# A change to a kernel

A Trainium2 kernel in raw Bass. Each change is traced through the code before it is run; then its result is given, and at the end why.

## The inputs

The reference program's inputs, by name, type and shape:

~~~text
L0_attn_hidden: float32 [8, 1024, 128]
L0_attn_w_norm_in: float32 [128]
L0_attn_w_in_proj: float32 [128, 1544]
L0_attn_conv_w: float32 [256, 1, 4]
L0_attn_conv_b: float32 [256]
L0_attn_w_dt: float32 [8, 256]
L0_attn_b_dt: float32 [256]
L0_attn_A_log: float32 [8]
L0_attn_D: float32 [8]
L0_attn_w_norm_out: float32 [256]
L0_attn_w_out_proj: float32 [256, 128]
L0_ffn_Wg: float32 [128, 8]
L0_ffn_W1: float32 [8, 128, 256]
L0_ffn_b1: float32 [8, 256]
L0_ffn_W2: float32 [8, 256, 128]
L0_ffn_b2: float32 [8, 128]
~~~

## The kernel

This version passes the check below. Parts that the changes do not touch are left out, as marked.

~~~python
from contextlib import ExitStack
import numpy as np
import concourse.bass as bass
from concourse import mybir
ALU = mybir.AluOpType
ACT = mybir.ActivationFunctionType
F32 = mybir.dt.float32
F32R = mybir.dt.float32r
BF16 = mybir.dt.bfloat16
AX = mybir.AxisListType.X
P = 128
BATCH, SEQ, D = 8, 1024, 128
TOK = BATCH * SEQ
TILES = TOK // P
TG = 4
GT = TG * P
GROUPS = TOK // GT
GB = SEQ // GT
DI, NH, HD, NS, KC = 256, 8, 32, 64, 4
NP = NH // 2
HH = NH // 2
SLOTS = 4
NB = DI // P
O_X, O_B, O_C, O_DT = DI, 2 * DI, 2 * DI + NH * NS, 2 * DI + 2 * NH * NS
PROJ = O_DT + NH
WCOLS = O_DT + DI
# ... lines 27 to 30 left out
NE, FH = 8, 256
# ... lines 32 to 35 left out
        self.sem, self.per = nc.alloc_semaphore(name), per
    def of(self, idx, k=None):
        return idx * self.per + (self.per if k is None else k)
def due(idx):
    return not isinstance(idx, int) or idx >= 0
def apart(eng, idx):
    if not isinstance(idx, int):
# ... lines 43 to 45 left out
def build(nc, hidden, w_norm_in, w_in, conv_w, conv_b, w_dt, b_dt, a_log, d_skip, w_norm_out, w_out,
          wg, w1, b1, w2, b2, out):
    xall = nc.alloc_sbuf_tensor("xall", [P, TILES, D], F32)
    banks = [nc.alloc_psum_tensor(f"bank{i}", [P, 512], F32) for i in range(8)]
    with ExitStack() as front_buffers:
        att = attention(nc, front_buffers, xall, banks, hidden, w_norm_in, w_in, conv_w, conv_b, w_dt, b_dt, a_log,
                        d_skip, w_norm_out, w_out)
    with ExitStack() as expert_buffers:
        moe = experts(nc, expert_buffers, xall, banks, att, wg, w1, b1, w2, b2, out)
# ... lines 55 to 75 left out
def static(a, n):
    return slice(a, a + n)
def dynamic(a, n):
    return bass.ds(a, n)
def col(i, w=P):
    return slice(i * w, (i + 1) * w)
def attention(nc, buffers, xall, banks, hidden, w_norm_in, w_in, conv_w, conv_b, w_dt, b_dt, a_log,
              d_skip, w_norm_out, w_out):
    def keep(name, shape, dt=F32):
        return nc.alloc_sbuf_tensor(name, shape, dt)
    def sb(name, shape, dt=F32):
        return buffers.enter_context(nc.sbuf_tensor(name, shape, dt))
    def sig(name, per=1):
        return Signal(nc, name, per)
    PE, DVE, SE, PL = nc.tensor, nc.vector, nc.scalar, nc.gpsimd
    ident = keep("ident", [P, P])
    ones = keep("ones", [P, P])
    zeros = keep("zeros", [P, 1])
    neghalf = keep("neghalf", [P, TG])
    rank = keep("rank", [P, TG, NE])
    sel_a = keep("sel_a", [P, NH], BF16)
    rows1 = keep("rows1", [P, NH, GT], BF16)
    sel_e = keep("sel_e", [P, NB, P], BF16)
    dcol = keep("dcol", [P, NB])
    wo = keep("wo", [P, NB, D])
    s1 = keep("ln1_scale", [P, TILES])
    nb1 = keep("ln1_shift", [P, TILES])
    parts = keep("parts", [P, 2, GT], BF16)
    edec = keep("edec", [P, 2, NB, P])
    tdec = keep("tdec", [P, 2, NP])
    m_flat = keep("m", [P, 2 * NH * P])
    mg_flat = keep("mg", [P, 2 * NH * P])
    m = m_flat[:].rearrange("p (b h l) -> p b h l", b=2, h=NH)
    mg = mg_flat[:].rearrange("p (b h l) -> p b h l", b=2, h=NH)
# ... lines 110 to 117 stand in the diff
    ysq = keep("ysq", [P, 2, NB, P])
    ysum = keep("ysum", [P, 2, P])
    og = keep("og", [P, 2, TG, D + 2])
    pt = keep("pt", [P, 4, TG])
# ... lines 122 to 132 stand in the diff
    st6 = sb("st6", [P, TG, 6])
    mv = sb("mv", [P, TG, 2])
    lnt = sb("lnt", [P, 6, TG])
    thi = sb("thi", [P, GT], F32R)
    tlo = sb("tlo", [P, GT], F32R)
    dtv = sb("dtv", [P, NB, GT])
    dta = sb("dta", [P, NB, GT])
    cs = sb("cs", [NH, GT])
    mid = sb("mid", [NH, GT], BF16)
    xraw = sb("xraw", [P, 2, NB, KC - 1 + GT])
    xsig = sb("xsig", [P, NB, GT])
    zsig = sb("zsig", [P, NB, GT])
    wraw, wf = m_flat[:, 0:PROJ], mg_flat[:, 0:WCOLS]
    wdt_rows, wdt_in_t = m_flat[0:NH, PROJ:PROJ + DI], m_flat[0:NH, PROJ + DI:PROJ + DI + P]
    wo_raw = mg_flat[:, WCOLS:WCOLS + NB * D].rearrange("p (n d) -> p n d", n=NB)
    hsum = sb("hsum", [P, NB, NH])
# ... lines 149 to 154 left out
    alog = sb("alog", [NH, 1])
    ascale = sb("ascale", [NH, 1])
# ... lines 157 to 162 left out
    const_step = sig("pool_constants_built", 1)
# ... lines 164 to 166 left out
    cleared = sig("buffers_cleared", 1)
    ln_stats = sig("ln_stats_ready", 2 * TG)
    coef_step = sig("ln1_coefficient_steps", 10)
    h_ready = sig("h_ready", TG)
    fr_done = sig("front_products_done", 16)
    thi_ready = sig("thi_ready")
    tlo_ready = sig("tlo_ready")
    dtv_ready = sig("dtv_ready", NB)
    dta_ready = sig("softplus_tail_ready", 4)
    dtr_ready = sig("softplus_ready")
    scan_ready = sig("log_decay_scanned", TG)
    rows_ready = [nc.alloc_semaphore(f"log_decay_rows_ready{u}") for u in range(2)]
    part_ready = sig("log_decay_parts_ready", 5)
    xraw_ready = sig("xraw_ready", NB)
    hist_ready = sig("conv_history_ready")
    conv_step = sig("conv_steps", NB * KC + 1)
# ... lines 183 to 190 stand in the diff
    zt_ready = sig("zt_ready")
# ... lines 192 to 198 stand in the diff
    ss_done = sig("state_products_done")
    e_ready = sig("decay_rows_ready", 3)
    m_ready = sig("decays_ready", 2)
    btok_ready = sig("btok_ready")
    xtok_ready = sig("xtok_ready")
    ysq_ready = sig("ysq_ready")
    ysum_ready = sig("y_squares_summed")
    og_ready = sig("og_ready")
    mm_ready = sig("decays_masked", 2)
    xw_ready = sig("xw_ready", 2)
    dec_ready = sig("state_decayed")
    y4_ready = sig("y_gated")
    mg_ready = sig("scores_decayed", 2)
    state_ready = sig("state_ready", 2)
    y_step = sig("y_steps", 4)
    post_pool1 = sig("post_rms", 2)
    xn_ready = sig("xn_ready", TG)
    post_dve1 = sig("post_stats", 3 * TG)
    post_pool2 = sig("post_ln2", 2)
    centred = sig("post_centred", TG)
    x2_ready = sig("x2_ready", TG)
    def fr_uses(f, g):
# ... lines 221 to 227 stand in the diff
                seq.append((("xtr", n // SLOTS), xtok_ready, g * TG + n // SLOTS, 1))
            seq.append(((key,), s, f, k) if f is not None else None)
        return seq
    FRONT = [["h", "dt0", "dt1", "x0"], ["x1", "b0", "b1", "b2"], ["b3", "a", "z0", "z1"], ["c0", "c1", "c2", "c3"]]
    BLOCK = {"dt0": O_DT, "dt1": O_DT + P, "x0": O_X, "x1": O_X + P, "z0": 0, "z1": P}
    BLOCK.update({f"b{j}": O_B + j * P for j in range(NP)})
    BLOCK.update({f"c{j}": O_C + j * P for j in range(NP)})
    FR_INDEX = {k: n for n, k in enumerate(sum(FRONT, []))}
    class Front:
        def __init__(self, g, f, before):
            self.seq, self.before = fr_uses(f, g), before
            self.at = {u[0]: n for n, u in enumerate(self.seq) if u}
        def bank(self, *key):
            return banks[self.at[key] % 2]
        def free(self, eng, *key):
            both = self.before + self.seq
# ... lines 244 to 249 left out
    def load_all(sp):
# ... lines 251 to 265 left out
        for n in range(NB):
            for q in range(P // HD):
                hh = n * (P // HD) + q
                sp.dma_start(dcol[q * HD:(q + 1) * HD, n:n + 1],
                             d_skip[hh:hh + 1].rearrange("(h o) -> h o", o=1).to_broadcast([HD, 1]), **small
# ... lines 271 to 273 left out
    V_LOADS = (6 + NH) * 16
    CONST_IDENT = 3
    def pool_identity(pl):
        PL.memset(neghalf[:], -0.5).then_inc(const_step.sem, 1)
        PL.memset(ident[:], 0.0).then_inc(const_step.sem, 1)
        pl.wait_ge(const_step.sem, 2)
        PL.affine_select(out=ident[:], in_=ident[:], compare_op=ALU.not_equal, fill=1.0, base=0,
                         pattern=[[-1, P]], channel_multiplier=1).then_inc(const_step.sem, 1)
        pl.wait_ge(const_step.sem, CONST_IDENT)
    def pool_selectors(pl):
        PL.memset(sel_a[:], 0.0).then_inc(const_step.sem, 1)
        done = CONST_IDENT + 1
        for k in range(PARTS):
            pl.wait_ge(const_step.sem, done)
            PL.affine_select(out=sel_a[:], in_=sel_a[:], compare_op=ALU.not_equal, fill=1.0, base=-32 * k,
                             pattern=[[-1, NH]], channel_multiplier=1).then_inc(const_step.sem, 1)
            done += 1
        assert done == CONST_HEADS
        for buf in (hsum, sel_e, parts):
            PL.memset(buf[:], 0.0).then_inc(const_step.sem, 1)
            done += 1
        pl.wait_ge(const_step.sem, done)
        for n in range(NB):
            for q in range(P // HD):
                PL.memset(hsum[q * HD:(q + 1) * HD, n, n * 4 + q:n * 4 + q + 1], 1.0).then_inc(const_step.sem, 1)
                done += 1
        for k in range(PARTS):
            pl.wait_ge(const_step.sem, done)
            PL.affine_select(out=parts[:], in_=parts[:], compare_op=ALU.not_equal, fill=1.0, base=-32 * k - NH,
                             pattern=[[0, 2], [0, GT]], channel_multiplier=1).then_inc(const_step.sem, 1)
            for n in range(NB):
                v = sel_e[:, n, :].rearrange("p (q d) -> p q d", d=HD)
                PL.affine_select(out=v, in_=v, compare_op=ALU.not_equal, fill=1.0, base=-32 * k - 4 * n,
                                 pattern=[[-1, P // HD], [0, HD]], channel_multiplier=1).then_inc(const_step.sem, 1)
            done += 1 + NB
        assert done == CONSTS
# ... lines 310 to 316 stand in the diff
    def dve_row_constants(dve, u):
        dve.wait_ge(const_step.sem, CONST_HEADS)
# ... lines 319 to 325 stand in the diff
    def dve_prepare(dve):
        dve.wait_ge(w_loaded, W_LOADS)
        DVE.tensor_scalar(wf[:, 0:O_DT], wraw[:, 0:O_DT], wn_in[:, 0:1], None, ALU.mult).then_inc(prep.sem, 1)
        dve.wait_ge(prep_pe.sem, 1)
        DVE.tensor_copy(wdt_in_t, banks[7][0:NH, 0:P]).then_inc(prep.sem, 1)
        dve.wait_ge(prep_act.sem, 1)
        DVE.tensor_tensor(wlo[:, 0:O_DT], wf[:, 0:O_DT], whi[:, 0:O_DT].bitcast(F32), ALU.subtract
                          ).then_inc(prep.sem, 1)
        dve.wait_ge(prep_pe.sem, 2)
        DVE.tensor_scalar(wf[:, O_DT:WCOLS], banks[6][:, 0:DI], wn_in[:, 0:1], None, ALU.mult
                          ).then_inc(prep.sem, 1)
        dve.wait_ge(prep_act.sem, 2)
        DVE.tensor_tensor(wlo[:, O_DT:WCOLS], wf[:, O_DT:WCOLS], whi[:, O_DT:WCOLS].bitcast(F32), ALU.subtract
                          ).then_inc(prep.sem, 1)
    def dve_prepare_small(dve):
        dve.wait_ge(v_loaded, V_LOADS)
# ... lines 342 to 345 left out
        DVE.tensor_scalar(ascale[:], alog[:], -1.0 / HD, None, ALU.mult).then_inc(prep.sem, 1)
    def pe_prepare(pe):
        pe.wait_ge(const_step.sem, CONST_IDENT)
        pe.wait_ge(w_loaded, W_LOADS)
        PE.transpose(banks[7][0:NH, 0:P], wraw[:, O_DT:PROJ], ident[:]).then_inc(prep_pe.sem, 1)
        pe.wait_ge(prep.sem, 2)
        PE.matmul(banks[6][:, 0:DI], wdt_in_t, wdt_rows, start=True, stop=True).then_inc(prep_pe.sem, 1)
    def act_prepare(act):
        act.wait_ge(prep.sem, 1)
        SE.activation(whi[:, 0:O_DT], wf[:, 0:O_DT], ACT.Copy).then_inc(prep_act.sem, 1)
# ... lines 356 to 358 left out
        SE.activation(whi[:, O_DT:WCOLS], wf[:, O_DT:WCOLS], ACT.Copy).then_inc(prep_act.sem, 1)
        act.wait_ge(v_loaded, V_LOADS)
        SE.activation(alog[:], alog[:], ACT.Exp).then_inc(prep_act.sem, 1)
# ... lines 362 to 406 left out
    def act_h(act, f, par, dyn):
# ... lines 408 to 410 left out
        for i in range(TG):
            x = xall[:, dyn(f * TG + i, 1), :].rearrange("p o d -> p (o d)")
            SE.activation(h[:, par, i, :], x, ACT.Identity, scale=lnt[:, 0, i:i + 1], bias=lnt[:, 1, i:i + 1]
                          ).then_inc(h_ready.sem, 1)
    def pe_front(pe, f, par, fr, i, slot):
        key = FRONT[i][slot]
        bank = fr.bank(key)
        fr.free(pe, key)
        if key == "h":
            pe.wait_ge(h_ready.sem, h_ready.of(f))
            for i in range(TG):
                mm = PE.transpose(bank[:, col(i)], h[:, par, i, :], ident[:])
        elif key == "a":
            if isinstance(f, int) and f == 0:
                pe.wait_ge(const_step.sem, CONSTS)
            pe.wait_ge(dtr_ready.sem, dtr_ready.of(f))
            for n in range(NB):
                mm = PE.matmul(bank[0:NH, :], hsum[:, n, :], dtv[:, n, :], start=n == 0, stop=n == NB - 1)
        else:
            if key == "dt0":
                pe.wait_ge(thi_ready.sem, thi_ready.of(f))
                pe.wait_ge(tlo_ready.sem, tlo_ready.of(f))
                if isinstance(f, int) and f == 0:
                    pe.wait_ge(prep.sem, PREP_PROJ)
            w = slice(BLOCK[key], BLOCK[key] + P)
            PE.matmul(bank[:], whi[:, w], thi[:], start=True, stop=False)
            PE.matmul(bank[:], whi[:, w], tlo[:], start=False, stop=False)
            mm = PE.matmul(bank[:], wlo[:, w], thi[:], start=False, stop=True)
        mm.then_inc(fr_done.sem, 1)
    def fdone(f, key):
        return fr_done.of(f, FR_INDEX[key] + 1)
    def act_front(act, f, par, fr, i, slot):
        key = FRONT[i][slot]
        if key == "h":
# ... lines 445 to 447 left out
            SE.activation(thi[:], fr.bank("h")[:], ACT.Copy).then_inc(thi_ready.sem, 1)
        if key in ("dt0", "dt1"):
# ... lines 450 to 453 left out
            SE.activation(dta[:, n, :], fr.bank(key)[:], ACT.Abs, bias=bdt[:, n:n + 1]).then_inc(dta_ready.sem, 1)
        if key in ("x0", "x1"):
# ... lines 456 to 458 left out
                if due(f - 1):
                    act.wait_ge(hist_ready.sem, hist_ready.of(f - 1))
                if due(f - 2):
                    act.wait_ge(conv_step.sem, conv_step.of(f - 2))
            SE.activation(xraw[:, par, n, KC - 1:], fr.bank(key)[:], ACT.Copy).then_inc(xraw_ready.sem, 1)
            act.wait_ge(dta_ready.sem, dta_ready.of(f, 2 + n))
            if n == 0:
                SE.activation(dta[:], dta[:], ACT.Exp, scale=-1.0).then_inc(dta_ready.sem, 1)
            else:
                SE.activation(dta[:], dta[:], ACT.Ln, bias=1.0).then_inc(dta_ready.sem, 1)
        if key in ("b0", "b1", "b2", "b3"):
            j = int(key[1])
            act.wait_ge(fr_done.sem, fdone(f, key))
            if j == 0 and due(f - 2):
                act.wait_ge(btr_done.sem, btr_done.of((f - 2) * TG + TG - 1))
                act.wait_ge(gg_done.sem, gg_done.of((f - 2) * TG + TG - 1))
# ... lines 475 to 485 stand in the diff
            if n == 0 and due(f - 2):
                act.wait_ge(y4_ready.sem, y4_ready.of((f - 2) * TG + TG - 1))
            SE.activation(zt[par][:, n, :], fr.bank(key)[:], ACT.Copy).then_inc(z_ready.sem, 1)
    def act_x_sigmoid(act, f, par, step):
        if step == 0:
            act.wait_ge(conv_step.sem, conv_step.of(f))
            if due(f - 1):
                act.wait_ge(xt_ready.sem, xt_ready.of(f - 1))
            SE.activation(xsig[:], xt[par][:], ACT.Exp, scale=-1.0).then_inc(xsig_step.sem, 1)
        if step == 1:
            act.wait_ge(xsig_step.sem, xsig_step.of(f, 1))
            SE.activation(xsig[:], xsig[:], ACT.Ln, bias=1.0).then_inc(xsig_step.sem, 1)
        if step == 2:
            act.wait_ge(xsig_step.sem, xsig_step.of(f, 2))
            SE.activation(xsig[:], xsig[:], ACT.Exp, scale=-1.0).then_inc(xsig_step.sem, 1)
    def act_z_sigmoid(act, f, par, step):
        if step == 0:
            act.wait_ge(z_ready.sem, z_ready.of(f))
            if due(f - 1):
                act.wait_ge(zt_ready.sem, zt_ready.of(f - 1))
            SE.activation(zsig[:], zt[par][:], ACT.Exp, scale=-1.0).then_inc(zsig_step.sem, 1)
        if step == 1:
            act.wait_ge(zheld.sem, zheld.of(f))
            SE.activation(zsig[:], zsig[:], ACT.Ln, bias=1.0).then_inc(zsig_step.sem, 1)
# ... lines 510 to 520 stand in the diff
                dve.wait_ge(xraw_ready.sem, xraw_ready.of(f, n + 1))
                src = xraw[:, par, n, k:k + GT]
                if k == 0:
                    DVE.tensor_scalar(xt[par][:, n, :], src, cw[:, n, 0:1], cb[:, n:n + 1], ALU.mult, ALU.add
                                      ).then_inc(conv_step.sem, 1)
                else:
                    dve.wait_ge(conv_step.sem, conv_step.of(f, (k - 1) * NB + n + 1))
                    DVE.scalar_tensor_tensor(out=xt[par][:, n, :], in0=src, scalar=cw[:, n, k:k + 1],
                                             in1=xt[par][:, n, :], op0=ALU.mult, op1=ALU.add
                                             ).then_inc(conv_step.sem, 1)
    def dve_front(dve, f, par, fr, i, slot):
        key = FRONT[i][slot]
        pr = lambda k: parts[32 * k:32 * k + NH, par, :]
        if key == "h":
            dve.wait_ge(thi_ready.sem, thi_ready.of(f))
            if due(f - 1):
                dve.wait_ge(fr_done.sem, fr_done.of(f - 1, 16))
            DVE.tensor_tensor(tlo[:], fr.bank("h")[:], thi[:].bitcast(F32), ALU.subtract).then_inc(tlo_ready.sem, 1)
        if key in ("dt0", "dt1"):
# ... lines 540 to 543 left out
            DVE.tensor_scalar(dtv[:, n, :], fr.bank(key)[:], bdt[:, n:n + 1], 0.0, ALU.add, ALU.max
                              ).then_inc(dtv_ready.sem, 1)
        if key == "x1":
            dve.wait_ge(hist_ready.sem, hist_ready.of(f))
            if isinstance(f, int) and f == 0:
# ... lines 549 to 556 left out
        if key == "a":
            dve.wait_ge(fr_done.sem, fdone(f, "a"))
            if due(f - 1):
                dve.wait_ge(part_ready.sem, part_ready.of(f - 1))
            for i in range(TG):
                DVE.tensor_tensor_scan(cs[:, col(i)], ones[0:NH, :], fr.bank("a")[0:NH, col(i)], 0.0,
                                       ALU.mult, ALU.add).then_inc(scan_ready.sem, 1)
        if key == "z0":
            if isinstance(f, int) and f == 0:
                dve.wait_ge(const_step.sem, CONSTS)
            dve.wait_ge(scan_ready.sem, scan_ready.of(f))
            if due(f - 2):
                dve.wait_ge(ee_done.sem, ee_done.of((f - 2) * TG + TG - 1))
            DVE.tensor_scalar(pr(0), cs[:], ascale[:, 0:1], None, ALU.mult).then_inc(part_ready.sem, 1)
            dve.wait_ge(part_ready.sem, part_ready.of(f, 1))
            DVE.scalar_tensor_tensor(out=cs[:], in0=cs[:], scalar=ascale[:, 0:1], in1=pr(0),
# ... lines 573 to 583 stand in the diff
            dve.wait_ge(part_ready.sem, part_ready.of(f, 2))
            DVE.tensor_copy(mid[:], cs[:]).then_inc(part_ready.sem, 1)
            DVE.tensor_copy(pr(1), cs[:]).then_inc(part_ready.sem, 1)
            dve.wait_ge(part_ready.sem, part_ready.of(f, 3))
            DVE.tensor_tensor(pr(2), cs[:], mid[:], ALU.subtract).then_inc(part_ready.sem, 1)
        if key == "c3":
            dve.wait_ge(xsig_step.sem, xsig_step.of(f))
            DVE.tensor_tensor(xt[par][:], xsig[:], xt[par][:], ALU.mult).then_inc(xt_ready.sem, 1)
    def pool_silu_z(pl, g, par):
        pl.wait_ge(zsig_step.sem, zsig_step.of(g))
        apart(pl, g)
        PL.tensor_tensor(zt[par][:], zsig[:], zt[par][:], ALU.mult).then_inc(zt_ready.sem, 1)
    def pool_history(pl, f, par, first_of_batch):
        if due(f - 2):
            pl.wait_ge(conv_step.sem, conv_step.of(f - 2))
        if first_of_batch:
            apart(pl, f)
            PL.memset(xraw[:, par, :, 0:KC - 1], 0.0).then_inc(hist_ready.sem, 1)
        else:
            if due(f - 1):
                pl.wait_ge(xraw_ready.sem, xraw_ready.of(f - 1))
            apart(pl, f)
            PL.tensor_copy(xraw[:, par, :, 0:KC - 1], xraw[:, 1 - par, :, GT:GT + KC - 1]
                           ).then_inc(hist_ready.sem, 1)
    def pool_softplus(pl, f):
        pl.wait_ge(dta_ready.sem, dta_ready.of(f))
        pl.wait_ge(dtv_ready.sem, dtv_ready.of(f))
        apart(pl, f)
        PL.tensor_tensor(dtv[:], dtv[:], dta[:], ALU.add).then_inc(dtr_ready.sem, 1)
    def pe_decays(pe, t, i, g, par, seq):
        c = col(i)
        if i == 0:
            pe.wait_ge(part_ready.sem, part_ready.of(g))
            pe.wait_ge(rows_ready[par], 16 * PARTS * (seq + 1))
# ... lines 618 to 637 stand in the diff
            pe.wait_ge(xt_ready.sem, xt_ready.of(g))
        fr.free(pe, "xtr", i)
        for n in range(NB):
            mm = PE.transpose(fr.bank("xtr", i)[:, col(n)], xt[par][:, n, c], ident[:])
        mm.then_inc(xtr_done.sem, 1)
        if due(t - 1):
            pe.wait_ge(state_ready.sem, state_ready.of(t - 1))
        for j in range(NP):
            mm = PE.transpose(banks[7][:, col(j)], bt[par][:, j, c], ident[:])
        mm.then_inc(btr_done.sem, 1)
        if due(t - 1):
            pe.wait_ge(y_step.sem, y_step.of(t - 1, 3))
        for n in range(NB):
            PE.matmul(banks[6][:, col(n)], sel_e[:, n, :], parts[:, par, c], start=True, stop=True,
                      skip_group_check=True)
        last = parts[:, par, i * P + P - 1:i * P + P]
        PE.matmul(banks[6][:, DI:DI + NH], last.to_broadcast([P, P]), sel_a[:], start=True, stop=True,
                  skip_group_check=True).then_inc(ee_done.sem, 1)
    def pe_out_tile(pe, t, tp, last=False):
        pe.wait_ge(y4_ready.sem, y4_ready.of(t))
        pe.wait_ge(ysum_ready.sem, ysum_ready.of(t))
        if last:
            pe.wait_ge(state_ready.sem, state_ready.of(t))
        else:
            pe.wait_ge(btok_ready.sem, btok_ready.of(t + 1))
        bank = banks[7]
        for n in range(NB):
            PE.matmul(bank[:, 0:D], y4[:, tp, n, :], wo[:, n, :], start=n == 0, stop=n == NB - 1)
        PE.matmul(bank[:, D:2 * D], ysum[:, tp, :], ones[:], start=True, stop=True).then_inc(oo_done.sem, 1)
    def pe_y(pe, t, i, g, par, tp, first_tile):
# ... lines 668 to 685 stand in the diff
        pe.wait_ge(xw_ready.sem, xw_ready.of(t))
# ... lines 687 to 694 stand in the diff
        for hf in range(2):
            act.wait_ge(dd_done.sem, dd_done.of(t, hf + 1))
            if hf == 0 and due(t - 2):
                act.wait_ge(mg_ready.sem, mg_ready.of(t - 2))
                act.wait_ge(xw_ready.sem, xw_ready.of(t - 2))
            SE.activation(m[:, tp, hf * HH:(hf + 1) * HH, :], banks[2 + hf][:].rearrange("p (h l) -> p h l", l=P),
                          ACT.Exp).then_inc(m_ready.sem, 1)
    def act_turned(act, t, i, tp, fr):
        act.wait_ge(xtr_done.sem, xtr_done.of(t))
        if due(t - 2):
            act.wait_ge(yy_done.sem, yy_done.of(t - 2))
            act.wait_ge(xw_ready.sem, xw_ready.of(t - 2))
        SE.activation(xtok[:, tp, :], fr.bank("xtr", i)[:, 0:DI], ACT.Copy).then_inc(xtok_ready.sem, 1)
        act.wait_ge(btr_done.sem, btr_done.of(t))
        if due(t - 2):
            act.wait_ge(ss_done.sem, ss_done.of(t - 2))
        SE.activation(btok[:, tp, :], banks[7][:], ACT.Copy).then_inc(btok_ready.sem, 1)
# ... lines 712 to 715 left out
        SE.activation(edec[:, tp, :, :], banks[6][:, 0:DI].rearrange("p (n l) -> p n l", l=P),
                      ACT.Exp).then_inc(e_ready.sem, 1)
        for q in range(2):
            rows = slice(q * NS, (q + 1) * NS)
            SE.activation(tdec[rows, tp, :], banks[6][rows, DI + q:DI + NH:2], ACT.Exp).then_inc(e_ready.sem, 1)
    def act_square(act, t, tp):
# ... lines 722 to 724 left out
        SE.activation(ysq[:, tp, :, :], y4[:, tp, :, :], ACT.Square).then_inc(ysq_ready.sem, 1)
    def act_out(act, t, i, par, g):
# ... lines 727 to 730 left out
        SE.activation(og[:, par, i, 0:D + 1], banks[7][:, 0:D + 1], ACT.Copy).then_inc(og_ready.sem, 1)
    def pool_squares(pl, t, tp):
        pl.wait_ge(ysq_ready.sem, ysq_ready.of(t))
        if due(t - 2):
            pl.wait_ge(oo_done.sem, oo_done.of(t - 2))
        apart(pl, t)
        PL.tensor_tensor(ysum[:, tp, :], ysq[:, tp, 0, :], ysq[:, tp, 1, :], ALU.add).then_inc(ysum_ready.sem, 1)
    def pool_tile(pl, t, i, g, par, tp, first_tile):
        for hf in range(2):
            v = m[:, tp, hf * HH:(hf + 1) * HH, :]
            pl.wait_ge(m_ready.sem, m_ready.of(t, hf + 1))
            apart(pl, t)
            PL.affine_select(out=v, in_=v, compare_op=ALU.is_ge, fill=0.0, base=0, pattern=[[0, HH], [1, P]],
                             channel_multiplier=-1).then_inc(mm_ready.sem, 1)
        if not first_tile:
            pool_squares(pl, t - 1, 1 - tp)
        pl.wait_ge(xtok_ready.sem, xtok_ready.of(t))
        if due(t - 2):
            pl.wait_ge(ss_done.sem, ss_done.of(t - 2))
# ... lines 750 to 765 stand in the diff
            pl.wait_ge(zt_ready.sem, zt_ready.of(g))
        pl.wait_ge(y_step.sem, y_step.of(t))
        if due(t - 2):
            pl.wait_ge(oo_done.sem, oo_done.of(t - 2))
        apart(pl, t)
        PL.tensor_tensor(y4[:, tp, :, :], y1[:], zt[par][:, :, col(i)], ALU.mult).then_inc(y4_ready.sem, 1)
    def dve_scores(dve, t, tp):
        if due(t - 2):
# ... lines 774 to 780 stand in the diff
    def dve_y(dve, t, i, par, tp):
        dve.wait_ge(yy_done.sem, yy_done.of(t))
        dve.wait_ge(e_ready.sem, e_ready.of(t))
        if due(t - 1):
            dve.wait_ge(y4_ready.sem, y4_ready.of(t - 1))
        DVE.tensor_tensor(y1[:], banks[6][:, DI:2 * DI].rearrange("p (n l) -> p n l", l=P), edec[:, tp, :, :],
                          ALU.mult).then_inc(y_step.sem, 1)
        for n in range(NB):
            DVE.scalar_tensor_tensor(out=y2[:, n, :], in0=xt[par][:, n, col(i)], scalar=dcol[:, n:n + 1],
                                     in1=banks[6][:, col(n)], op0=ALU.mult, op1=ALU.add).then_inc(y_step.sem, 1)
        dve.wait_ge(y_step.sem, y_step.of(t, 3))
        DVE.tensor_tensor(y1[:], y1[:], y2[:], ALU.add).then_inc(y_step.sem, 1)
    def dve_state(dve, t, tp, last_of_batch):
        dve.wait_ge(ss_done.sem, ss_done.of(t))
        dve.wait_ge(dec_ready.sem, dec_ready.of(t))
# ... lines 796 to 806 stand in the diff
        apart(pl, g)
        PL.tensor_scalar(pt[:, 0, :], og[:, par, :, D], 1.0 / DI, RMS_EPS, ALU.mult, ALU.add
                         ).then_inc(post_pool1.sem, 1)
        pl.wait_ge(post_pool1.sem, post_pool1.of(g, 1))
        apart(pl, g)
        PL.tensor_tensor(pt[:, 1, :], pt[:, 0, :], neghalf[:], ALU.pow).then_inc(post_pool1.sem, 1)
    def dve_xn(dve, g, dyn):
        if due(g - 1):
            dve.wait_ge(x2_ready.sem, x2_ready.of(g - 1))
        for i in range(TG):
            t1 = dyn(g * TG + i, 1)
            DVE.tensor_scalar(ob[:, i, :], xall[:, t1, :].rearrange("p o d -> p (o d)"), s1[:, t1], nb1[:, t1],
                              ALU.mult, ALU.add).then_inc(xn_ready.sem, 1)
    def dve_post1(dve, g, par):
        dve.wait_ge(post_pool1.sem, post_pool1.of(g))
        for i in range(TG):
# ... lines 823 to 850 left out
    def run(eng, what, b, u, last, moe=None):
        g = b * GB + u
        dyn = static if isinstance(b, int) else dynamic
        par = u
        ahead = not (last and u == GB - 1)
        f = g + 1 if ahead else None
        prior = fr_uses(g, g - 1 if not (isinstance(g, int) and g == 0) else None)
        if isinstance(g, int) and g == 0:
            prior = [x for x in prior if x]
        fr = Front(g, f, prior)
        norm = not (last)
        for i in range(TG):
            t, tp = g * TG + i, i % 2
            what(eng, t=t, i=i, g=g, f=f, par=par, tp=tp, fr=fr, dyn=dyn, norm=norm, moe=None if ahead else moe, seq=b,
                 end_of_batch=u == GB - 1 and i == TG - 1, begin=isinstance(t, int) and t == 0, fu=(u + 1) % GB)
# ... lines 866 to 919 left out
    def dve_body(dve, t, i, g, f, par, tp, fr, dyn, norm, moe, seq, end_of_batch, begin, fu):
        has_post = not (isinstance(g, int) and g == 0)
# ... lines 922 to 944 left out
        if i == 0 and has_post and not (isinstance(g, int) and g == 1):
# ... lines 946 to 950 left out
    def pool_body(pl, t, i, g, f, par, tp, fr, dyn, norm, moe, seq, end_of_batch, begin, fu):
        pool_tile(pl, t, i, g, par, tp, begin)
        has_post = not (isinstance(g, int) and g == 0)
# ... lines 954 to 977 left out
    def tensor_program(pe, moe):
        pe_prepare(pe)
        fr = Front(None, 0, [])
        for i in range(TG):
            for slot in range(SLOTS):
                pe_front(pe, 0, 0, fr, i, slot)
        pe.wait_ge(cleared.sem, CLEARED + 1)
        pe.wait_ge(const_step.sem, ALL_CONSTS)
# ... lines 986 to 988 left out
    def scalar_program(act, moe):
        act.preload_act_table_set("natural_log_exp_and_others")
        act_prepare(act)
        fr = Front(None, 0, [])
        for i in range(TG):
            for slot in range(SLOTS):
                act_front(act, 0, 0, fr, i, slot)
                if i == 2 and slot == 0:
# ... lines 997 to 999 left out
                if i == 2 and slot == SLOTS - 1:
# ... lines 1001 to 1006 left out
        act.wait_ge(const_step.sem, ALL_CONSTS)
# ... lines 1008 to 1010 left out
    def vector_program(dve, moe):
# ... lines 1012 to 1019 left out
        fr = Front(None, 0, [])
        for i in range(TG):
            for slot in range(SLOTS):
                dve_front(dve, 0, 0, fr, i, slot)
                if i == 0 and slot == 0:
                    dve_row_constants(dve, 0)
        dve_row_constants(dve, 1)
        dve.wait_ge(const_step.sem, ALL_CONSTS)
        dve.wait_ge(loaded1, 16)
        over_sequences(dve, dve_body, moe)
        moe.dve_route_a(dve, 0)
        dve_post2(dve, G_LAST - 1, static)
        dve_xn(dve, G_LAST, static)
        moe.dve_route_b(dve, 0)
        moe.dve_route_c(dve, 0, 0)
        dve_post1(dve, G_LAST, 1)
        dve_post1_stats(dve, G_LAST)
    def dve_finish(dve):
        dve_post2(dve, G_LAST, static)
    def gpsimd_program(pl, moe):
        pool_identity(pl)
        pool_norm(pl, 0, static)
        moe.pool_constants(pl)
        pool_history(pl, 0, 0, True)
# ... lines 1044 to 1050 stand in the diff
        pool_squares(pl, T_LAST, T_LAST % 2)
        pool_post1(pl, G_LAST, 1)
        pool_post2(pl, G_LAST)
    def row_copies(sp, b, u):
        g = GB * b + u
        sp.wait_ge(part_ready.sem, part_ready.of(g))
        if due(g - 2):
            sp.wait_ge(dd_done.sem, dd_done.of((g - 2) * TG + TG - 1))
        for k in range(PARTS):
            sp.dma_start(rows[u][32 * k + NH:32 * k + NH + 1, :, :], parts[32 * k:32 * k + NH, u, :]
                         ).then_inc(rows_ready[u], 16)
    def sync_program(sp):
        load_all(sp)
        for u in range(GB):
            sp.wait_ge(cleared.sem, CLEARED + 1 + u)
            row_copies(sp, 0, u)
        with sp.Fori(1, BATCH) as b:
# ... lines 1068 to 1072 left out
        sp.wait_ge(ctd_ready.sem, ctd_ready.of(G_LAST))
# ... lines 1074 to 1092 left out
def experts(nc, buffers, xall, banks, att, wg_d, w1_d, b1_d, w2_d, b2_d, out):
    def sb(name, shape, dt=F32):
        return buffers.enter_context(nc.sbuf_tensor("moe_" + name, shape, dt))
    def sig(name, per=1):
        return Signal(nc, "moe_" + name, per)
    PE, DVE, SE, PL = nc.tensor, nc.vector, nc.scalar, nc.gpsimd
    ident, neghalf = att.ident, att.neghalf
    up_banks, down_banks, turn_bank, logit_bank = banks[2:6], banks[6:8], banks[0], banks[1]
# ... lines 1101 to 1114 left out
    thi = sb("t_hi", [P, 2, GT], F32R)
    tlo = sb("t_lo", [P, 2, GT], F32R)
    tf = sb("t", [P, GT])
# ... lines 1118 to 1120 left out
    hid = sb("hid", [P, 2, FB, GT])
# ... lines 1122 to 1128 left out
    const_step = sig("ranks_made", 1)
# ... lines 1130 to 1157 left out
    def pool_constants(pl):
        for e in range(NE):
            PL.memset(rank[:, :, e:e + 1], float(NE - e)).then_inc(const_step.sem, 1)
    def act_prepare(act):
        act.wait_ge(loaded, LOADS)
        SE.activation(w1hi[:], w1f[:], ACT.Copy).then_inc(prep_act.sem, 1)
# ... lines 1164 to 1170 left out
    def pe_first(pe):
        pe.wait_ge(loaded, LOADS)
        pe.wait_ge(att.xtok_ready.sem, att.xtok_ready.of(att.t_last))
        PE.transpose(logit_bank[:, 0:NE * FB], b1row[:], ident[0:NE * FB, 0:NE * FB]).then_inc(prep_pe.sem, 1)
# ... lines 1175 to 1177 left out
    def dve_stats(dve, f, dyn):
        if isinstance(f, int) and f == 0:
# ... lines 1180 to 1211 left out
    def pe_turn(pe, f):
# ... lines 1213 to 1216 left out
        for i in range(TG):
            mm = PE.transpose(turn_bank[:, col(i)], h[:, i, :], ident[:])
        mm.then_inc(turned.sem, 1)
    def act_turned(act, f, par):
# ... lines 1221 to 1223 left out
        SE.activation(thi[:, par, :], turn_bank[:], ACT.Copy).then_inc(thi_ready.sem, 1)
        if due(f - 1):
            act.wait_ge(logits.sem, logits.of(f - 1))
        SE.activation(tf[:], turn_bank[:], ACT.Copy).then_inc(tf_ready.sem, 1)
# ... lines 1228 to 1234 left out
    def pe_logits(pe, f):
# ... lines 1236 to 1238 left out
        for i in range(TG):
            mm = PE.matmul(logit_bank[:, i * NE:(i + 1) * NE], tf[:, col(i)], wg[:], start=True, stop=True,
                           skip_group_check=True)
        mm.then_inc(logits.sem, 1)
    def wide(v):
        return v.rearrange("p (t o) -> p t o", o=1).to_broadcast([P, TG, NE])
# ... lines 1245 to 1254 left out
    def act_exp(act, f):
# ... lines 1256 to 1258 left out
        SE.activation(route[:, 1], route[:, 0], ACT.Exp).then_inc(exp_ready.sem, 1)
    def dve_route_b(dve, f):
        d, e, r = route[:, 0], route[:, 1], lambda k: route[:, 2 + k]
        dve.wait_ge(route_a.sem, route_a.of(f))
        if isinstance(f, int) and f == 0:
            dve.wait_ge(const_step.sem, const_step.of(0, NE))
        DVE.scalar_tensor_tensor(out=r(0), in0=d, scalar=0.0, in1=rank[:], op0=ALU.is_equal,
                                 op1=ALU.mult).then_inc(route_b.sem, 1)
# ... lines 1267 to 1271 left out
        DVE.scalar_tensor_tensor(out=r(2), in0=r(1), scalar=-1e30, in1=d, op0=ALU.mult,
                                 op1=ALU.add).then_inc(route_b.sem, 1)
# ... lines 1274 to 1300 left out
    def pe_up(pe, g, par, e):
# ... lines 1302 to 1304 left out
        for n in range(FB):
            k = e * FB + n
            bank = up_banks[k % 4]
# ... lines 1308 to 1312 left out
            w = slice(n * P, (n + 1) * P)
            PE.matmul(bank[:], w1hi[:, e, w], thi[:, par, :], start=True, stop=False)
            PE.matmul(bank[:], w1hi[:, e, w], tlo[:, par, :], start=False, stop=False)
            PE.matmul(bank[:], w1lo[:, e, w], thi[:, par, :], start=False, stop=True).then_inc(up_done.sem, 1)
    def act_hidden(act, g, e):
        for n in range(FB):
# ... lines 1319 to 1322 left out
            SE.activation(hid[:, e % 2, n, :], up_banks[k % 4][:], ACT.Relu, bias=b1[:, k:k + 1]
                          ).then_inc(hid_ready.sem, 1)
    def pe_down(pe, g, e):
        bank = down_banks[e % 2]
# ... lines 1327 to 1333 left out
        for i in range(TG):
            for n in range(FB):
                mm = PE.matmul(bank[:, col(i)], hid[:, e % 2, n, col(i)], w2[:, e, n, :], start=n == 0,
                               stop=n == FB - 1, skip_group_check=True)
        mm.then_inc(down_done.sem, 1)
    DVE_B2 = (3, 4)
    def pool_bias(pl, g, par):
# ... lines 1341 to 1344 left out
        for e in [e for e in range(NE) if e not in DVE_B2]:
            b = b2[:, e, :].rearrange("p (o d) -> p o d", o=1).to_broadcast([P, TG, D])
            s = scores[:, par, :, e:e + 1].to_broadcast([P, TG, D])
# ... lines 1348 to 1359 left out
    def dve_mix(dve, g, par, e, last=False):
# ... lines 1361 to 1366 left out
        for i in range(TG):
            y, s = down_banks[e % 2][:, col(i)], scores[:, par, i, e:e + 1]
# ... lines 1369 to 1388 left out
    def dve_post1(dve, g, par, last=False):
# ... lines 1390 to 1410 left out
    def dve_post2(dve, g, par, b, dyn):
# ... lines 1412 to 1416 left out
        if not (isinstance(b, int) and b == 0):
# ... lines 1418 to 1424 left out
        g, par = 2 * b + u, u
# ... lines 1426 to 1436 left out
        g, par = 2 * b + u, u
# ... lines 1438 to 1444 left out
        g, par = 2 * b + u, u
# ... lines 1446 to 1484 left out
    def sync_program(sp):
# ... lines 1486 to 1489 left out
        sp.dma_start(b2[:], b2_d.rearrange("(o e) d -> o e d", o=1).to_broadcast([P, NE, D])).then_inc(loaded, 16)
# ... lines 1491 to 1554 left out
~~~

## The check

Each version is built for the chip and then run in the instruction-level simulator with its race detector on. The run must end, and the outputs must be finite and agree with the reference within bounds. A version can fail by a data race, a semaphore race, a deadlock, NaN or inf, wrong values, a read of memory that it has not written, or a refusal by the build. The simulator fills memory that was never written with NaN and refuses most reads of bytes that still belong to an earlier tile.

## Change 1, to the kernel above

~~~diff
--- before.py
+++ after.py
@@ -110,8 +110,8 @@
     btok = keep("btok", [P, 2, NP * P])
     xtok = keep("xtok", [P, 2, DI])
     xw = keep("xw", [P, 2, DI])
-    state = keep("state", [P, 2, NP, HD])
-    decayed = keep("decayed", [P, NP, HD])
+    state = keep("state", [P, 2, NP, 2, HD])
+    decayed = keep("decayed", [P, NP, 2, HD])
     y1 = keep("y1", [P, NB, P])
     y2 = keep("y2", [P, NB, P])
     y4 = keep("y4", [P, 2, NB, P])
@@ -122,11 +122,11 @@
     ob = keep("ob", [P, TG, D])
     pst6 = keep("pst6", [P, TG, 6])
     pmv = keep("pmv", [P, TG, 2])
-    bt1, ct1 = keep("bt1", [P, NP, GT]), keep("ct1", [P, NP, TG, 2, P])
+    bt1, ct1 = keep("bt1", [P, NP, GT]), keep("ct1", [P, NP, GT])
     xt1, zt1 = keep("xt1", [P, NB, GT]), keep("zt1", [P, NB, GT])
     rows = [sb("rows0", [P, NH, GT], BF16), rows1]
     bt = [sb("bt0", [P, NP, GT]), bt1]
-    ct = [sb("ct0", [P, NP, TG, 2, P]), ct1]
+    ct = [sb("ct0", [P, NP, GT]), ct1]
     xt = [sb("xt0", [P, NB, GT]), xt1]
     zt = [sb("zt0", [P, NB, GT]), zt1]
     h = sb("h", [P, 2, TG, D])
@@ -183,8 +183,8 @@
     xsig_step = sig("x_sigmoid_steps", 3)
     xt_ready = sig("xt_ready")
     bt_ready = sig("bt_ready", NP)
-    cta_ready = sig("c_by_act_ready", 6)
-    ctd_ready = sig("c_by_dve_ready", 2)
+    cta_ready = sig("c_by_act_ready", 3)
+    ctd_ready = sig("c_by_dve_ready")
     zsig_step = sig("z_sigmoid_steps", 3)
     zheld = sig("z_held")
     z_ready = sig("z_ready", NB)
@@ -192,7 +192,7 @@
     btr_done = sig("b_turned")
     xtr_done = sig("x_turned")
     dd_done = sig("log_decays_done", 2)
-    gg_done = sig("scores_done", 2)
+    gg_done = sig("scores_done")
     ee_done = sig("decay_rows_done")
     oo_done = sig("out_projected")
     yy_done = sig("y_products_done")
@@ -221,7 +221,7 @@
         products = [("h", tlo_ready, 1), ("dt0", dtv_ready, 1), ("dt1", dtv_ready, 2), ("x0", xraw_ready, 1),
                     ("x1", xraw_ready, 2), ("b0", bt_ready, 1), ("b1", bt_ready, 2), ("b2", bt_ready, 3),
                     ("b3", bt_ready, 4), ("a", scan_ready, TG), ("z0", z_ready, 1), ("z1", z_ready, 2),
-                    ("c0", cta_ready, 2), ("c1", ctd_ready, 2), ("c2", cta_ready, 4), ("c3", cta_ready, 6)]
+                    ("c0", cta_ready, 1), ("c1", ctd_ready, 1), ("c2", cta_ready, 2), ("c3", cta_ready, 3)]
         seq = []
         for n, (key, s, k) in enumerate(products):
             if g is not None and n % SLOTS == SLOTS // 2:
@@ -310,7 +310,7 @@
     CONST_HEADS = CONST_IDENT + 1 + PARTS
     CONSTS = CONST_HEADS + 3 + NB * 4 + PARTS * (1 + NB)
     CLEARED = 2
-    ALL_CONSTS = CONSTS + 3
+    ALL_CONSTS = CONSTS + 1
     def dve_clear(dve):
         DVE.memset(ones[:], 1.0).then_inc(cleared.sem, 1)
         DVE.memset(state[:], 0.0).then_inc(cleared.sem, 1)
@@ -319,7 +319,6 @@
         heads = sel_a[:].rearrange("p (h o) -> p h o", o=1).to_broadcast([P, NH, GT])
         DVE.tensor_scalar(rows[u][:], heads, -1.0, None, ALU.mult).then_inc(cleared.sem, 1)
     def pool_clear(pl):
-        PL.memset(ct[1][:], 0.0).then_inc(const_step.sem, 1)
         PL.memset(og[:], 0.0).then_inc(const_step.sem, 1)
     PREP_PROJ = 5
     PREP = PREP_PROJ + NB + 1
@@ -475,11 +474,9 @@
             SE.activation(bt[par][:, j, :], fr.bank(key)[:], ACT.Copy).then_inc(bt_ready.sem, 1)
         if key in ("c0", "c2", "c3"):
             act.wait_ge(fr_done.sem, fdone(f, key))
-            if key == "c0" and isinstance(f, int) and f == 0:
-                act.wait_ge(const_step.sem, CONSTS + 1)
             if key == "c0" and due(f - 2):
                 act.wait_ge(yy_done.sem, yy_done.of((f - 2) * TG + TG - 1))
-            split_c(SE.copy, int(key[1]), par, fr, cta_ready)
+            SE.copy(ct[par][:, int(key[1]), :], fr.bank(key)[:]).then_inc(cta_ready.sem, 1)
         if key in ("z0", "z1"):
             n = int(key[1])
             act.wait_ge(fr_done.sem, fdone(f, key))
@@ -510,11 +507,6 @@
         if step == 2:
             act.wait_ge(zsig_step.sem, zsig_step.of(f, 2))
             SE.activation(zsig[:], zsig[:], ACT.Exp, scale=-1.0).then_inc(zsig_step.sem, 1)
-    def split_c(copy, j, par, fr, ready):
-        for q in range(2):
-            rows = slice(q * NS, (q + 1) * NS)
-            copy(ct[par][rows, j, :, q, :], fr.bank(f"c{j}")[rows, :].rearrange("p (t l) -> p t l", l=P)
-                 ).then_inc(ready.sem, 1)
     def dve_conv(dve, f, par, taps):
         for k in taps:
             for n in range(NB):
@@ -573,11 +565,9 @@
                                      op0=ALU.mult, op1=ALU.subtract).then_inc(part_ready.sem, 1)
         if key == "c1":
             dve.wait_ge(fr_done.sem, fdone(f, "c1"))
-            if isinstance(f, int) and f == 0:
-                dve.wait_ge(const_step.sem, CONSTS + 1)
             if due(f - 2):
                 dve.wait_ge(yy_done.sem, yy_done.of((f - 2) * TG + TG - 1))
-            split_c(DVE.tensor_copy, 1, par, fr, ctd_ready)
+            DVE.tensor_copy(ct[par][:, 1, :], fr.bank("c1")[:]).then_inc(ctd_ready.sem, 1)
         if key == "c0":
             dve.wait_ge(zsig_step.sem, zsig_step.of(f, 1))
             DVE.tensor_scalar(zsig[:], zsig[:], EXP_MAX, None, ALU.min).then_inc(zheld.sem, 1)
@@ -618,20 +608,22 @@
         for hf in range(2):
             if due(t - 1):
                 pe.wait_ge(m_ready.sem, m_ready.of(t - 1, hf + 1))
-            PE.matmul(banks[2 + hf][:], parts[:, par, c], rows[par][:, hf * HH:(hf + 1) * HH, c], start=True,
+            PE.matmul(banks[2 + hf][:], parts[:, par, c], rows[par][:, hf::2, c], start=True,
                       stop=True).then_inc(dd_done.sem, 1)
     def pe_scores(pe, t, i, g, par, hf):
         if i == 0 and hf == 0:
             pe.wait_ge(bt_ready.sem, bt_ready.of(g))
             pe.wait_ge(cta_ready.sem, cta_ready.of(g))
             pe.wait_ge(ctd_ready.sem, ctd_ready.of(g))
-        bank = banks[4 + hf]
-        if due(t - 1):
-            pe.wait_ge(mg_ready.sem, mg_ready.of(t - 1, hf + 1))
-        for j in range(2):
-            mm = PE.matmul(bank[:, col(j, 2 * P)], bt[par][:, 2 * hf + j, col(i)],
-                           ct[par][:, 2 * hf + j, i, :, :], start=True, stop=True)
-        mm.then_inc(gg_done.sem, 1)
+        if hf == 0 and due(t - 1):
+            pe.wait_ge(mg_ready.sem, mg_ready.of(t - 1))
+        for j in (2 * hf, 2 * hf + 1):
+            for q in range(2):
+                half = slice(q * NS, (q + 1) * NS)
+                mm = PE.matmul(banks[4 + q][:, col(j)], bt[par][half, j, col(i)], ct[par][half, j, col(i)],
+                               start=True, stop=True, skip_group_check=True)
+        if hf == 1:
+            mm.then_inc(gg_done.sem, 1)
     def pe_turns(pe, t, i, g, par, fr):
         c = col(i)
         if i == 0:
@@ -668,18 +660,19 @@
         pe.wait_ge(xtok_ready.sem, xtok_ready.of(t))
         pe.wait_ge(e_ready.sem, e_ready.of(t))
         pe.wait_ge(mg_ready.sem, mg_ready.of(t, 1))
-        for hd in range(NH):
-            if hd == HH:
+        for slot in range(NH):
+            if slot == HH:
                 pe.wait_ge(mg_ready.sem, mg_ready.of(t, 2))
+            hd = 2 * (slot % HH) + slot // HH
             q, n = hd % 4, hd // 4
-            PE.matmul(banks[6][q * HD:(q + 1) * HD, col(n)], xtok[:, tp, hd * HD:(hd + 1) * HD], mg[:, tp, hd, :],
+            PE.matmul(banks[6][q * HD:(q + 1) * HD, col(n)], xtok[:, tp, hd * HD:(hd + 1) * HD], mg[:, tp, slot, :],
                       start=True, stop=True, skip_group_check=True)
         if due(t - 1):
             pe.wait_ge(state_ready.sem, state_ready.of(t - 1))
         for hd in range(NH):
             q, n = hd % 4, hd // 4
             mm = PE.matmul(banks[6][q * HD:(q + 1) * HD, DI + n * P:DI + (n + 1) * P],
-                           state[:, 1 - tp, hd // 2, :], ct[par][:, hd // 2, i, hd % 2, :],
+                           state[:, 1 - tp, hd // 2, hd % 2, :], ct[par][:, hd // 2, col(i)],
                            start=True, stop=True, skip_group_check=True)
         mm.then_inc(yy_done.sem, 1)
         pe.wait_ge(btok_ready.sem, btok_ready.of(t))
@@ -687,8 +680,8 @@
         if due(t - 1):
             pe.wait_ge(og_ready.sem, og_ready.of(t - 1))
         for j in range(NP):
-            n = j // 2
-            mm = PE.matmul(banks[7][:, col(j)], btok[:, tp, col(j)], xw[:, tp, col(n)], start=True, stop=True,
+            mm = PE.matmul(banks[7][:, col(j, 2 * HD)], btok[:, tp, col(j)], xw[:, tp, col(j, 2 * HD)], start=True,
+                           stop=True,
                            skip_group_check=True)
         mm.then_inc(ss_done.sem, 1)
     def act_decays(act, t, tp):
@@ -750,16 +743,17 @@
         for hf in range(2):
             pl.wait_ge(mm_ready.sem, mm_ready.of(t, hf + 1))
             apart(pl, t)
-            PL.tensor_tensor(xw[:, tp, col(hf)].rearrange("p (h d) -> p h d", d=HD),
-                             xtok[:, tp, col(hf)].rearrange("p (h d) -> p h d", d=HD),
+            PL.tensor_tensor(xw[:, tp, :].rearrange("p (h d) -> p h d", d=HD)[:, hf::2, :],
+                             xtok[:, tp, :].rearrange("p (h d) -> p h d", d=HD)[:, hf::2, :],
                              m[:, tp, hf * HH:(hf + 1) * HH, P - 1:P].to_broadcast([P, HH, HD]),
                              ALU.mult).then_inc(xw_ready.sem, 1)
         pl.wait_ge(e_ready.sem, e_ready.of(t))
         if due(t - 1):
             pl.wait_ge(state_ready.sem, state_ready.of(t - 1))
         apart(pl, t)
-        PL.tensor_tensor(decayed[:], state[:, 1 - tp, :, :],
-                         tdec[:, tp, :].rearrange("p (j o) -> p j o", o=1).to_broadcast([P, NP, HD]),
+        PL.tensor_tensor(decayed[:].rearrange("p j q d -> p j (q d)"),
+                         state[:, 1 - tp, :, :, :].rearrange("p j q d -> p j (q d)"),
+                         tdec[:, tp, :].rearrange("p (j o) -> p j o", o=1).to_broadcast([P, NP, 2 * HD]),
                          ALU.mult).then_inc(dec_ready.sem, 1)
     def pool_gate(pl, t, i, g, par, tp):
         if i == 0:
@@ -774,7 +768,7 @@
             dve.wait_ge(yy_done.sem, yy_done.of(t - 2))
         for hf in range(2):
             heads = slice(hf * HH, (hf + 1) * HH)
-            dve.wait_ge(gg_done.sem, gg_done.of(t, hf + 1))
+            dve.wait_ge(gg_done.sem, gg_done.of(t))
             dve.wait_ge(mm_ready.sem, mm_ready.of(t, hf + 1))
             DVE.tensor_tensor(mg[:, tp, heads, :], banks[4 + hf][:].rearrange("p (h l) -> p h l", l=P),
                               m[:, tp, heads, :], ALU.mult).then_inc(mg_ready.sem, 1)
@@ -796,11 +790,10 @@
         for q in range(2):
             rows = slice(q * NS, (q + 1) * NS)
             if last_of_batch:
-                DVE.memset(state[rows, tp, :, :], 0.0).then_inc(state_ready.sem, 1)
+                DVE.memset(state[rows, tp, :, q, :], 0.0).then_inc(state_ready.sem, 1)
                 continue
-            s = banks[7][rows, :].rearrange("p (n k d) -> p n k d", n=NB, d=HD)[:, :, q:q + 7:6, :]
-            DVE.tensor_tensor(state[rows, tp, :, :].rearrange("p (n j) d -> p n j d", n=2), s,
-                              decayed[rows, :, :].rearrange("p (n j) d -> p n j d", n=2),
+            s = banks[7][rows, 0:DI].rearrange("p (j k d) -> p j k d", k=2, d=HD)[:, :, q, :]
+            DVE.tensor_tensor(state[rows, tp, :, q, :], s, decayed[rows, :, q, :],
                               ALU.add).then_inc(state_ready.sem, 1)
     def pool_post1(pl, g, par):
         pl.wait_ge(og_ready.sem, og_ready.of(g * TG + TG - 1))
@@ -1044,7 +1037,6 @@
         pool_selectors(pl)
         pool_norm(pl, 1, static)
         pool_softplus(pl, 0)
-        PL.memset(ct[0][:], 0.0).then_inc(const_step.sem, 1)
         pool_clear(pl)
         pl.wait_ge(cleared.sem, CLEARED)
         over_sequences(pl, pool_body, moe)
~~~

### Trace

**Step 1. The hunks in order.**
- `state` becomes [P,2,NP,2,HD], `decayed` [P,NP,2,HD].
- `ct0`/`ct1` lose the zero-padded head axis and become [P,NP,GT].
- `cta_ready` goes from 6 to 3 per group, `ctd_ready` from 2 to 1, `gg_done` from 2 to 1 per tile.
- `fr_uses` takes new counts for c0 to c3.
- `ALL_CONSTS` goes from CONSTS+3 to CONSTS+1, and both `ct` memsets go.
- ACT and DVE copies of c0 to c3 become single copies; two CONSTS+1 waits and `split_c` go.
- `pe_decays` takes `rows[par][:, hf::2, c]` into banks 2 and 3.
- `pe_scores` uses 64-partition operands into banks 4 and 5.
- `pe_y` maps slot to head and reads the new `state` and `ct`; state products take 64 columns of bank 7 each.
- Pool `xw` uses strided heads; Pool `decayed` is wider.
- `dve_scores` waits on `gg_done.of(t)`; `dve_state` has new slices.

**Step 2. Are bytes of `state` read without being written?** `DVE.memset(state[:], 0.0)` covers both parities and both q slots. Tile 0 reads `state[:, 1]`, which is zero. The DVE update writes only `state[rows, tp, :, q, :]`: partitions 0-63 in slot 0 and 64-127 in slot 1. The off-diagonal half stays zero for the whole run, and the batch-end memset clears the same diagonal half. Pool multiplies all of `state` into `decayed`, so zero times `tdec` is zero. PE and Pool wait on `cleared` before their loops. These reads have a writer.

**Step 3. Is the padding still algebraically replaced?** For head 5, j=2 and q=1. The lhsT `state[:, 1-tp, 2, 1, :]` is [128,32] with rows 0-63 zero; the rhs `ct[par][:, 2, col(i)]` is [128,128]. Head 4's C rows (0-63) meet zeros, leaving head 5's rows. Both halves of `ct` are written by the full copies, so nothing is NaN there.

**Step 4. Ready counts for C.** ACT runs c0, c2, c3, one increment each, giving 1, 2, 3; `fr_uses` lists 1, 2, 3. DVE runs c1 and `fr_uses` lists 1. `pe_scores` waits on `cta_ready.of(g)`=3(g+1) and `ctd_ready.of(g)`=g+1. For g=0 that is 3 and 1; for g=15, 48 and 16. WAR is covered by `yy_done.of((f - 2) * TG + TG - 1)` on both writers; the scores of those tiles precede that product on PE, whose matmuls complete in order. The sync wait `ctd_ready.of(G_LAST)` is 16, which is reached.

**Step 5. The constants.** After CONSTS, the printed Pool increments were `ct[0]`, `ct[1]` and `og`, three; only `og` remains, so CONSTS+1 is reached. The removed waits at c0 and c1 ordered the copies after the memsets of `ct`, which are gone. DVE still has CONSTS at z0, PE has CONSTS at "a", and PE, ACT and DVE still wait on ALL_CONSTS before their loops. No remaining wait asks for CONSTS+2 or more in the printed code.

**Step 6. Head order through decay and scores.** `rows[par][:, hf::2, c]` is 4 heads by 128 columns, 512 fp32, one bank. For hf=1 the heads are 1, 3, 5, 7, so `m` slot 4+j holds head 2j+1. Scores for q=1 go to bank 5 at `col(j)`, head 2j+1. `dve_scores` multiplies bank 4+hf with `m` slots hf*4 and up, so both agree. In `pe_y`, slots 0 to 3 give hd 0, 2, 4, 6, and slots 4 to 7 give 1, 3, 5, 7. Slot 6 is hd 5, and xtok columns 160:192 go to q=1, n=1. The output place is by head as before, so `zt`, `dcol` and `edec` still match. The wait for the second half still stands at slot 4, the first that reads it.

**Step 7. Are the row tiles in `pe_scores` legal and apart?** Operands start at partition 0 or 64, both on the same half, K=64. The Trainium skill's PSUM page says that different row tiles must not access one bank at the same time. Row tile 0 writes only bank 4 and row tile 64 only bank 5, since `banks[4 + q]` follows `half`. Every matmul has start=True on disjoint columns and nothing accumulates, so cleared bits do no harm. The pairs may overlap, but in different banks.

**Step 8. WAR on banks 4 and 5.** The hf=0 call now writes both banks, j=0 and 1. Its wait is `mg_ready.of(t - 1)`, both halves, 2t. For t=1 that is 2, after DVE has read bank 4 and bank 5 of tile 0. The hf=1 call writes the same banks at columns 256:512, and DVE must not be reading yet: `dve_scores` waits `gg_done.of(t)`, incremented by j=3, q=1, the last matmul. The TensorE page has matmuls completing in program order across tiles, so that one increment covers all eight.

**Step 9. Can the stronger waits close a cycle?** `mg_ready(t-1, 2)` needs `gg_done(t-1)` and `mm_ready(t-1, 2)`. The latter goes back to `m_ready` and `dd_done(t-1, 2)`, which PE has issued earlier. DVE's first half now waits until the hf=1 scores, but DVE formerly stopped there for its second half, before any later DVE work. The printed wait on `mg_ready(t, 1)` alone is in `pe_y`, followed by one for (t, 2). The order inside the PE body is left out; a harmful one would need `pe_y(t)` between the two score calls, which its own second wait already excluded.

**Step 10. The state product.** For j=3, lhsT btok columns 384:512 and rhs xw columns 192:256 (heads 6 and 7) go to bank 7 columns 192:256. The DVE view of 0:256 as (j k d) at k=q picks head 2j+q on rows q. Output, input and `decayed[rows, :, q, :]` are each [64,4,32]. There is one PSUM input and one SBUF input, starting at the same partition. The wait on `og_ready` before overwriting bank 7 is kept.

**Step 11. Pool `xw` and `decayed`.** For hf=1, xw heads 1, 3, 5, 7 take `m` slots 4 to 7 at column P-1, matching step 6. The views are [P,4,32] strided in SBUF. PE waits for both increments, and the reuse wait `ss_done.of(t - 2)` stays. `decayed` as [P,4,64] is multiplied by `tdec` broadcast, where partition half q holds head 2j+q. `state_ready.of(t - 1)` precedes it, and `dec_ready` orders the DVE overwrite after it.

**Step 12. Space and the expert overlay.** The two `ct` buffers shrink 8 KiB each; `state` and `decayed` grow 1.5 KiB together. Space only falls. Expert buffers now fall on different front buffers, since `ct0` is 8 KiB shorter. The waits before their loads after the `ctd_ready` wait are left out; the last group's par-1 buffers are `keep`, so the overlay cannot touch them.

**Step 13. Weighing.** No certain fault was met. The riskiest new access is the hf=0 score call writing bank 5, closed by `pe.wait_ge(mg_ready.sem, mg_ready.of(t - 1))`, with the DVE side closed by `gg_done.of(t)`. The residual doubt is the shifted overlay and the hidden body order. The forecast is a pass.

Verdict before the run: it passes the check (chance of passing: 86 in 100).

### Result

The version passed the check. It also gave the right result on a Trainium2 chip.

## Why change 1 passed

A near version deadlocked:

~~~text
DeadlockException: Deadlock detected!
simulate(): machine quiescent with 56 timeline(s) still parked — deadlock:
  core 0 I-309: parked on SemWait { wait: SyncWait { sync_type: semaphore, id: 154, ant_name: Some("scores_decayed"), wait_mode: sem_ge_imm, wait_value: Some(2), wait_reg: None }, receive_overhead_ns: 29 }
  core 0 I-3438: parked on SemWait { wait: SyncWait { sync_type: semaphore, id: 137, ant_name: Some("log_decays_done"), wait_mode: sem_ge_imm, wait_value: Some(3), wait_reg: None }, receive_overhead_ns: 8 }
[cut]
~~~

From that version to this one:

~~~diff
--- before.py
+++ after.py
@@ -769,5 +769,5 @@
         for hf in range(2):
             heads = slice(hf * HH, (hf + 1) * HH)
-            dve.wait_ge(gg_done.sem, gg_done.of(t, hf + 1))
+            dve.wait_ge(gg_done.sem, gg_done.of(t))
             dve.wait_ge(mm_ready.sem, mm_ready.of(t, hf + 1))
             DVE.tensor_tensor(mg[:, tp, heads, :], banks[4 + hf][:].rearrange("p (h l) -> p h l", l=P),
~~~

`gg_done` is now `sig("scores_done")`, one increment per tile, because each `pe_scores` call writes both bank 4 and bank 5 and only `if hf == 1:` increments. By the code's `idx * self.per + k`, `gg_done.of(t)` is t+1, so both DVE halves start after the tile's last score matmul.

The near version kept `gg_done.of(t, hf + 1)`. For tile 0 the second half waits for 2, but tile 0 supplies only 1. The second increment belongs to tile 1, and PE cannot produce it: `mg_ready.of(t - 1)` before those scores asks for 2, as does `mg_ready.of(t, 2)` in `pe_y` for tile 0. DVE has given only 1. That closes the cycle.

The message shows one instruction parked on `scores_decayed` for 2, and one on `log_decays_done` for 3, which is `dd_done.of(1, 1)`, ACT waiting for tile 1's decays. The parked PE wait is likely the one in `pe_y`; the PE body is left out, and the message names no engine.

Bank sharing is safe too. The PSUM page forbids two row tiles in one bank at once, and `banks[4 + q]` follows `half`. The given chip result agrees.

The trace in hindsight. Step 8 decided it: DVE waits for `gg_done.of(t)`, incremented by the last of eight score matmuls, and PE waits for 2 before tile 1. Step 9 checked the cycle but did not recount the DVE value against the new count per tile; the near version fails exactly there.

Step 12 is false in "the last group's par-1 buffers are `keep`": `h` and `xraw` also have a parity-1 half and are allocated with `sb`. Its overlay conclusion rested on left-out lines, as did step 9's body order. The pass settles both doubts for the simulator, and the chip run gave the right result. The other counts hold on recount, among them 48 and 16 for C, 8 KiB less per `ct` buffer, and 1.5 KiB more for `state` and `decayed`.

To carry over. When a semaphore's increments per tile are merged, recompute every wait that passes an explicit `k` to `of`: a `k` above the new count asks for the next tile's increment, and deadlocks if that tile waits for this consumer.
